# A change to a kernel

A Trainium2 kernel in raw Bass. Each change is traced through the code before it is run; then its result is given, and at the end why.

## The inputs

The reference program's inputs, by name, type and shape:

~~~text
x: float32 [256, 1024]
src: int32 [8192]
dst: int32 [8192]
L0_gnn_W_hh: float32 [2048, 1024]
L0_gnn_b_hh: float32 [1024]
L0_gnn_W_oo: float32 [2048, 1024]
L0_gnn_b_oo: float32 [1024]
L0_gnn_W_ho: float32 [2048, 1024]
L0_gnn_b_ho: float32 [1024]
L0_gnn_W_a: float32 [1024, 1]
L0_gnn_b_a: float32 [1]
L0_gnn_W_hn: float32 [2048, 1024]
L0_gnn_b_hn: float32 [1024]
L0_gnn_W_on: float32 [2048, 1024]
L0_gnn_b_on: float32 [1024]
L1_gnn_W: float32 [1024, 1024]
L1_gnn_a: float32 [1, 2048]
~~~

## The kernel

This version passes the check below. Parts that the changes do not touch are left out, as marked.

~~~python
from contextlib import ExitStack
import concourse.bass as bass
from concourse import mybir
P = 128
N = 256
D = 1024
E = 8192
NH = 64
E_HH, E_OO = 128, 640
E_ST = E_HH + E_OO
E_HO = E - E_ST
JH = E_HO // P
JS = JH // 2
JO = E_OO // P
# ... lines 15 to 21 stand in the diff
KC = D // P
NS = 4
NB = 4
SLOPE, EPS_L1, EPS_LN = 0.1, 1e-5, 1e-5
# ... lines 26 to 34 left out
def gnn_two_layers(nc, x, src, dst, W_hh, b_hh, W_oo, b_oo, W_ho, b_ho, W_a, b_a, W_hn, b_hn, W_on, b_on,
                   L1_W, L1_a, out):
    ctx = ExitStack()
    with ctx:
        def sb(name, shape, dt=F32, stack=ctx):
            return stack.enter_context(nc.sbuf_tensor(name, shape, dt))
        def sem(name):
            return ctx.enter_context(nc.semaphore(name))
        x_nat = sb("x_nat", [P, 2, D])
        xT_hi = sb("xT_hi", [P, KC, N], F32R)
        xT_lo = sb("xT_lo", [P, KC, N], F32R)
        before_lows = ExitStack()
        W_raw = sb("W_raw", [P, NS, 2, D], F32, before_lows)
        before_lows.close()
# ... lines 49 to 56 stand in the diff
        hi_3 = sb("hi_3", [P, D], F32R)
        ident = sb("ident", [P, P])
        irow = sb("irow", [P, N + 1])
        pcol = sb("pcol", [P, 2])
# ... lines 61 to 64 left out
        st_col = sb("st_col", [P, 2, 1 + JO], I32)
        st_colf = sb("st_colf", [P, 2, 1 + JO])
        keys = sb("keys", [P, NT, 3])
        steer = sb("steer", [1, NT + LAG, 4], I32)
        st_logit = sb("st_logit", [P, 1 + JO])
        part_f = sb("part_f", [P, 3, 1 + JO])
# ... lines 71 to 76 left out
        oh = sb("oh", [P, 2, 2, 2 * P], F32R)
# ... lines 78 to 82 left out
        small = sb("small", [P, 64])
        dots, dot_parts = (small[:, k:k + 4].rearrange("p (h k) -> p h k", h=2) for k in (34, 38))
        y_sums, less_mean, squares, rstd = (small[:, k:k + 4] for k in (46, 50, 54, 58))
        slopes = small[:, 14:16]
        eps_ln = sb("eps_ln", [P, 1])
        warm = sb("warm", [P, 2])
# ... lines 89 to 141 left out
        hi_01 = sb("hi_01", [P, 2, D], F32R, regions)
        behind_hi_01 = sb("behind_hi_01", [P, 2 * P], F32, regions)
        key_rows = sb("key_rows", [P, 2, NT * P], U8, regions)
        hi_2 = sb("hi_2", [P, D], F32R, regions)
        regions.close()
        last = ExitStack()
        PT = sb("PT", [P, 2, N], F32, last)
        zT_hi = sb("zT_hi", [P, KC, N], F32R, last)
        zT_lo = sb("zT_lo", [P, KC, N], F32R, last)
        z_both = sb("z_both", [P, KC, 2, 2, Q], F32R, last)
        x1 = sb("x1", [P, 2, D], F32, last)
        h1 = sb("h1", [P, 2, D], F32, last)
        y1 = sb("y1", [P, 2, D], F32, last)
        y2 = sb("y2", [P, 2, D], F32, last)
        bn_parts = sb("bn_parts", [Q, 2, D], F32R, last)
        pick_f = sb("pick_f", [Q, P + Q], F32, last)
# ... lines 158 to 164 stand in the diff
        ps = ctx.enter_context(nc.psum_tensor("ps", [P, 4096], F32))
        G0, G1 = ps[:, 0:2048], ps[:, 2048:4096]
        def flat(T, a=0, b=KC):
            return T[:, a:b, :].rearrange("p c n -> p (c n)")
        def row_of(t):
            return rows[:, t - 1, :] if t <= NR else last_rows[:]
        def bank(b):
            return ps[:, b * 512:(b + 1) * 512]
# ... lines 173 to 177 left out
        sources_in = [sem(f"sources_in{t}") for t in range(JO)]
        rows_in = [sem(f"rows_in{t}") for t in range(JO)]
# ... lines 180 to 184 left out
        biases_in = sem("biases_in")
        w_in = [sem(f"w_in{i}") for i in range(NS)]
        hi_made = sem("hi_made")
        lo_made = sem("lo_made")
        lo_pool = sem("lo_pool")
        chunk_used = sem("chunk_used")
# ... lines 191 to 194 left out
        act_step = sem("act_step")
        dve_step = sem("dve_step")
# ... lines 197 to 203 left out
        gathered = sem("gathered")
        reduced = sem("reduced")
# ... lines 206 to 208 left out
        scattered = sem("scattered")
# ... lines 210 to 214 left out
        squared = sem("squared")
        out_in = sem("out_in")
        stream = [("oo", W_oo, k) for k in range(0, 2 * KC, 2)]
        for k in range(0, KC, 2):
# ... lines 219 to 231 stand in the diff
            return chunks[n][0] != "hh"
# ... lines 233 to 241 stand in the diff
            return (len(in_ring(n)) - 1) % NB
# ... lines 243 to 263 stand in the diff
            return ACT_STAGES.index(s) + 1
        def dve_at(s):
            return DVE_STAGES.index(s) + 1
        block = ctx.enter_context(nc.Block())
        @block.sync
        def _(sp):
            def x_half(k):
                own = slice(k * D // 2, (k + 1) * D // 2)
                sp.dma_start(x_nat[:, :, own], x[:, own].rearrange("(h p) d -> p h d", p=P)).then_inc(x_in[k], 16)
            x_half(0)
            for n, (name, W, k) in enumerate(stream):
                if n >= NS:
                    last_of = 2 * (n - NS) + 1
                    if not split(last_of) or apart(last_of):
                        sp.wait_ge(chunk_used, last_of + 1)
                    else:
                        sp.wait_ge(lo_made, lo_count(last_of, False))
                    if lo_count(last_of, True):
                        sp.wait_ge(lo_pool, lo_count(last_of, True))
                sp.dma_start(W_raw[:, n % NS, :, :], W[k * P:(k + 2) * P, :].rearrange("(i p) d -> p i d", p=P)) \
# ... lines 284 to 286 left out
                if n == NS - 1:
                    sp.dma_start(bias_bc[:, 1, :], b_oo.partition_broadcast(P)).then_inc(biases_in, 16)
                    sp.dma_start(wa_bc[:], W_a.rearrange("d o -> (d o)").partition_broadcast(P)).then_inc(consts_in, 16)
                    sp.dma_start(ba_bc[:], b_a.partition_broadcast(P)).then_inc(consts_in, 16)
                    for to, b in ((bias_bc[:, 0, :], b_hh), (b_ho_bc[:], b_ho)):
                        sp.dma_start(to, b.partition_broadcast(P)).then_inc(biases_in, 16)
# ... lines 293 to 299 stand in the diff
            mine = [0]
            def link(ins):
                mine[0] += 1
                ins.then_inc(pool_done, 1)
                pool.wait_ge(pool_done, mine[0])
            ga = nc.gpsimd
            exact = dict(allow_small_or_imprecise_dtypes=True)
            ga.memset(eps_ln[:], EPS_LN).then_inc(eps_made, 1)
# ... lines 308 to 310 left out
            ga.iota(irow[:], pattern=[[1, N + 1]], base=0, channel_multiplier=0, **exact).then_inc(pool_done, 1)
# ... lines 312 to 329 left out
            def lows(a, b):
                for n in range(a, b):
                    if by_pool(n):
                        pool.wait_ge(hi_made, hi_count(n))
                        hi, lo = halves(n)
                        ga.tensor_tensor(lo, W_raw[:, n // 2 % NS, n % 2, :], hi.bitcast(F32), ALU.subtract) \
                          .then_inc(lo_pool, 1)
# ... lines 337 to 339 left out
            def add_targets(t):
                pool.wait_ge(sources_in[t - 1], 16)
                pool.indirect_dma_start(row_of(t), None, tab_dram[1], bass.IndirectOffsetOnAxis(st_col[:, 1, t:t + 1], 0),
                                        compute_op=ALU.add).then_inc(rows_in[t - 1], 16)
# ... lines 344 to 349 left out
            def ends(t):
                if t >= U:
                    pool.wait_ge(scattered, 1 + JO + t + 2 - U)
                pair = sc[:, t % U:t % U + 2, 0:2, :]
                link(ga.tensor_tensor(pair, irow[:, 1:Q + 1].unsqueeze(1).unsqueeze(1).broadcast_to([P, 2, 2, Q]),
                                      keys[:, t:t + 2, 0:2].unsqueeze(3).broadcast_to([P, 2, 2, Q]), ALU.subtract))
                ga.tensor_scalar(pair, pair, 0.0, None, ALU.is_equal).then_inc(ends_made, 1)
            pool.wait_ge(dve_step, dve_at("key_u8"))
            pool.dma_start(key_dram.rearrange("k t m -> t k m"), key_u8[:]).then_inc(keys_out, 16)
            pool.wait_ge(keys_out, 16)
            for a, b in ((0, 2), (2, NT)):
                if a:
                    pool.wait_ge(chunk_used, END["hh"])
                pool.dma_start(key_rows[:, :, a * P:b * P],
                               key_dram[:, a:b, :].rearrange("k t m -> k (t m)").partition_broadcast(P)) \
                                   .then_inc(keys_back if a else first_keys_back, 16)
            for q in range(2):
                for i, part in enumerate((xT_hi, xT_lo) if q == 0 else (xT_lo, xT_hi)):
# ... lines 368 to 376 stand in the diff
            ga.nop().then_inc(pick_made, 1)
            pool.wait_ge(biases_in, 112)
            ga.tensor_scalar(bias_bc[:, 1, :], bias_bc[:, 1, :], -1.0, None, ALU.mult).then_inc(less_target, 1)
            pool.wait_ge(pe_step, pe_at("x1T1"))
            ga.tensor_scalar(x1[:], x1[:], -1.0, None, ALU.add).then_inc(x1_less_one, 1)
        @block.scalar
        def _(act):
            sa = nc.scalar
# ... lines 385 to 391 left out
            def high(n):
                act.wait_ge(w_in[n // 2 % NS], 16 * (n // 2 // NS + 1))
                if len(in_ring(n)) > NB and not apart(n):
                    act.wait_ge(chunk_used, in_ring(n)[-1 - NB] + 1)
                sa.copy(halves(n)[0], W_raw[:, n // 2 % NS, n % 2, :]).then_inc(hi_made, 1)
            def highs(a, b):
                for n in range(a + NB, min(b + NB, len(chunks))):
                    high(n)
            def x_high(k):
                act.wait_ge(pe_step, pe_at(f"xT{k}"))
                sa.copy(flat(xT_hi, 4 * k, 4 * k + 4), G0[:, k * D:(k + 1) * D]).then_inc(act_step, 1)
            def places(k):
                own = slice(k * Q, (k + 1) * Q)
                sa.copy(place_no[:, own, :], irow[:, own].unsqueeze(2).broadcast_to([P, Q, JS])).then_inc(places_made, 1)
# ... lines 406 to 410 left out
            def static_onehots(k):
                act.wait_ge(st_dist_made, 2 * (1 + JO))
                sa.activation(st_oh[:, k, :, :], st_oh[:, k, :, :], ACT.Relu, bias=1.0, scale=-1.0).then_inc(st_oh_made, 1)
# ... lines 414 to 426 left out
            sa.copy(hh_x[:].rearrange("p k c n -> p (k c n)"), G0).then_inc(act_step, 1)
            high(10)
            high(11)
            act.wait_ge(dve_step, dve_at("ooA_out"))
# ... lines 431 to 443 left out
            act.wait_ge(chunk_used, END["ooB"])
            sa.copy(tabs[:, 1, :, :].rearrange("p h d -> p (h d)"), G0).then_inc(act_step, 1)
            act.wait_ge(act_step, act_at("ooB_out"))
# ... lines 447 to 449 left out
            def take(T, kind, b):
                sa.copy(T[:, kind, :, :].rearrange("p h n -> p (h n)"), bank(b)).then_inc(act_step, 1)
# ... lines 452 to 455 left out
            def table_high(tab, acc, a, b, f=0, width=D):
                for q in range(a, b):
                    r = (q % 2) * Q
                    sa.copy(tab[0:Q, q, f:f + width], acc[r:r + Q, (q // 2) * D + f:(q // 2) * D + f + width]) \
                        .then_inc(quarter_hi, 1)
            act.wait_ge(dve_step, dve_at("hoA_b"))
# ... lines 462 to 464 left out
            for n in range(END["hh"], END["hh"] + NB + 2):
                high(n)
            act.wait_ge(scattered, JO)
            take(S_log, 1, 2)
            act.wait_ge(scattered, 1 + JO)
# ... lines 470 to 478 stand in the diff
            table_high(B_tab, G1, 2, 4, 0, D // 2)
            act.wait_ge(chunk_used, END["hoB"])
            table_high(B_tab, G1, 2, 4, D // 2, D // 2)
            def distance(j):
                sa.activation(oh_dist[:, j % 2, :, :], key_rows[:, :, 2 * j * P:2 * (j + 1) * P], ACT.Abs,
                              bias=pcol[:, 1:2]).then_inc(dist_made, 1)
            def onehot(j):
                act.wait_ge(dist_made, j + 1)
                if j >= 2:
                    act.wait_ge(gathered, 2 * j - 2)
                sa.activation(oh[:, j % 2, :, :], oh_dist[:, j % 2, :, :], ACT.Relu, bias=1.0, scale=-1.0) \
                  .then_inc(oh_made, 1)
            def scale_ends(t):
                act.wait_ge(ends_made, t // 2 + 1)
                act.wait_ge(reduced, t + 1)
                sa.activation(sc[:, t % U, 2, :], sc[:, t % U, 1, :], ACT.Copy, scale=keys[:, t, 2:3]) \
# ... lines 495 to 497 left out
            onehot(0)
            act.wait_ge(keys_back, 16)
            distance(1)
            for j in range(1, NT // 2):
# ... lines 502 to 525 stand in the diff
            act.wait_ge(dve_step, dve_at("maxima"))
            for h in range(2):
                sa.activation(S_log[:, :, h, :], S_log[:, :, h, :], ACT.Exp, bias=small[:, h:h + 1]) \
                    .then_inc(act_step, 1)
            high(UX + 2)
            high(UX + 3)
            for s in range(2):
                act.wait_ge(pe_step, pe_at(f"zT{s}"))
                sa.copy(flat(zT_hi, 4 * s, 4 * s + 4), G0[:, 0:D]).then_inc(act_step, 1)
                act.wait_ge(act_step, act_at(f"zT{s}"))
                for q in range(2):
                    ins = sa.copy(z_both[:, 4 * s:4 * s + 4, q, q, :],
# ... lines 538 to 544 stand in the diff
            def root(a, b, nth):
# ... lines 546 to 558 stand in the diff
            sa.copy(y2[Q:P, 0, :], G1[0:Q, 0:D]).then_inc(act_step, 1)
            high(END["upd"] + 2)
            high(END["upd"] + 3)
            act.wait_ge(dve_step, dve_at("mean0"))
            deviation(0, x1[:, 0, :])
            root(0, 1, 1)
            high(END["upd"] + 4)
            x1_high(0, 0, KC // 2, "x1T0a")
            act.wait_ge(dve_step, dve_at("mean1"))
            deviation(1, x1[:, 1, :])
            root(1, 2, 2)
            high(END["upd"] + 5)
# ... lines 571 to 575 left out
            def h_copy(h, a, b):
                sa.copy(h1[:, h, a:b], G1[:, h * D + a:h * D + b]).then_inc(act_step, 1)
# ... lines 578 to 581 left out
            act.wait_ge(dve_step, dve_at("dots0"))
            h_copy(0, 0, D)
            act.wait_ge(dve_step, dve_at("dots1a"))
# ... lines 585 to 587 left out
            act.wait_ge(dve_step, dve_at("dots1"))
            powers(1)
            h_copy(1, 512, D)
            def positive(h, a, b):
                sa.activation(y1[:, h, a:b], G1[:, h * D + a:h * D + b], ACT.Relu).then_inc(act_step, 1)
            def exponential(h, a, b):
                sa.activation(y2[:, h, a:b], G1[:, h * D + a:h * D + b], ACT.Exp, scale=small[:, 6 + h:7 + h]) \
                    .then_inc(act_step, 1)
            act.wait_ge(pe_step, pe_at("hp0"))
            act.wait_ge(dve_step, dve_at("row_sums"))
            exponential(0, 0, D)
            positive(0, 0, D)
            for part, (a, b) in ((1, (0, 512)), (2, (512, D))):
                act.wait_ge(pe_step, pe_at(f"hp{part}"))
# ... lines 602 to 613 stand in the diff
            mine = [0]
            def link(ins):
                mine[0] += 1
                ins.then_inc(dve_done, 1)
                dve.wait_ge(dve_done, mine[0])
            said = [0]
            def stage(name):
                assert DVE_STAGES[said[0]] == name, name
                said[0] += 1
                v.nop().then_inc(dve_step, 1)
            def low(n):
                if not by_pool(n):
                    dve.wait_ge(hi_made, hi_count(n))
                    hi, lo = halves(n)
                    v.tensor_tensor(lo, W_raw[:, n // 2 % NS, n % 2, :], hi.bitcast(F32), ALU.subtract).then_inc(lo_made, 1)
            def lows(a, b):
                for n in range(a, b):
                    low(n)
            def x_low(k):
                own = (4 * k, 4 * k + 4)
                dve.wait_ge(act_step, act_at(f"xT{k}"))
# ... lines 635 to 698 left out
            dve.wait_ge(chunk_used, END["ooA"])
            dve.wait_ge(biases_in, 48)
# ... lines 701 to 734 left out
            def oo_logit(t):
                dve.wait_ge(rows_in[t - 1], 16)
                link(v.scalar_tensor_tensor(junk[:], row_of(t), 0.0, wa_bc[:], ALU.max, ALU.mult,
                                            accum_out=st_logit[:, t:t + 1]))
            def hh_logit():
                acc = G0[:, 0:D]
                dve.wait_ge(chunk_used, END["hh"])
                link(v.tensor_tensor(acc, acc, bias_bc[:, 0, :], ALU.add))
                link(v.scalar_tensor_tensor(junk[:], acc, 0.0, wa_bc[:], ALU.max, ALU.mult,
                                            accum_out=st_logit[:, 0:1]))
# ... lines 745 to 751 left out
            def static_operands(t, nth):
                if nth >= 2:
                    dve.wait_ge(scattered, nth - 1)
# ... lines 755 to 794 left out
            dve.wait_ge(act_step, act_at("C_hh"))
# ... lines 796 to 799 left out
            dve.wait_ge(chunk_used, END["hoA"])
# ... lines 801 to 808 left out
            dve.wait_ge(act_step, act_at("C_oo"))
# ... lines 810 to 818 left out
            static_operands(0, JO)
            lows(END["hh"] + NB, END["hoB"])
            for kind, sums in ((1, "L_oo"), (0, "L_hh")):
                dve.wait_ge(act_step, act_at(sums))
# ... lines 823 to 825 left out
            link(v.tensor_reduce(small[:, 44:46], top, AX, ALU.max))
            low_quarter(B_tab, G1, 4, 0, 2)
            low_quarter(B_tab, G1, 6, 2, 4, 0, D // 2)
# ... lines 829 to 841 stand in the diff
            dve.wait_ge(act_step, act_at("counts"))
            mean_logits(2)
            link(v.tensor_reduce(small[:, 2:4], S_log[:, 2, :, :], AX, ALU.max))
            link(v.tensor_tensor(small[:, 2:4], small[:, 2:4], small[:, 44:46], ALU.max))
            link(v.tensor_scalar(small[:, 0:2], small[:, 2:4], -1.0, None, ALU.mult))
            stage("maxima")
            for h in range(2):
                dve.wait_ge(act_step, act_at(f"soft{h}"))
                link(v.tensor_tensor(S_log[:, :, h, :], S_log[:, :, h, :], S_cnt[:, :, h, :], ALU.mult))
                link(v.tensor_tensor(S_log[:, 0, h, :], S_log[:, 0, h, :], S_log[:, 1, h, :], ALU.add))
                link(v.scalar_tensor_tensor(S_log[:, 0, h, :], S_log[:, 0, h, :], 1.0, S_log[:, 2, h, :],
                                            ALU.mult, ALU.add, accum_out=small[:, 4 + h:5 + h]))
            link(v.tensor_scalar(small[:, 6:8], small[:, 4:6], 0.0, None, ALU.is_equal))
            link(v.tensor_tensor(small[:, 4:6], small[:, 4:6], small[:, 6:8], ALU.add))
            link(v.reciprocal(small[:, 6:8], small[:, 4:6]))
            for h in range(2):
                link(v.tensor_scalar(S_log[:, 0, h, :], S_log[:, 0, h, :], small[:, 6 + h:7 + h], None, ALU.mult))
            stage("P")
            dve.wait_ge(pe_step, pe_at("PT"))
# ... lines 861 to 869 stand in the diff
                link(v.tensor_tensor(flat(zT_lo, *own), G0[:, 0:D], flat(zT_hi, *own).bitcast(F32), ALU.subtract))
                for q in range(2):
                    of = (slice(None), slice(*own), slice(q * Q, (q + 1) * Q))
                    link(v.tensor_copy(z_both[:, slice(*own), q, 1 - q, :], zT_lo[of]))
# ... lines 874 to 882 stand in the diff
                                            accum_out=y_sums[rows_of, 0:1]))
            def mean(h, name):
                link(v.tensor_scalar(less_mean[:, h:h + 1], y_sums[:, h:h + 1], -1.0 / D, None, ALU.mult))
                stage(name)
            def inverse(a, b, name):
                dve.wait_ge(act_step, act_at(name))
                link(v.reciprocal(rstd[:, a:b], deviations[:, a:b]))
            def normalise(dest, part, h):
                link(v.tensor_scalar(dest, part, less_mean[:, h:h + 1], rstd[:, h:h + 1], ALU.add, ALU.mult))
            def x1_low(h, a, b, name):
                dve.wait_ge(act_step, act_at(name))
# ... lines 894 to 898 left out
            dve.wait_ge(act_step, act_at("q0_low"))
            merge(G0[0:Q, D:2 * D], y2[0:Q, 0, :], slice(0, Q))
            dve.wait_ge(act_step, act_at("q1_low"))
# ... lines 902 to 907 left out
            dve.wait_ge(chunk_used, END["upd"])
            link(v.scalar_tensor_tensor(y1[:, 1, :], G1[:, D:2 * D], 0.0, x_nat[:, 1, :], ALU.max, ALU.add,
                                        accum_out=y_sums[:, 1:2]))
# ... lines 911 to 929 left out
            dve.wait_ge(pe_step, pe_at("h_0"))
# ... lines 931 to 939 left out
            dve.wait_ge(chunk_used, END["h1"])
# ... lines 941 to 948 left out
            for h in range(2):
                dve.wait_ge(act_step, act_at(f"exp{h}"))
# ... lines 951 to 956 left out
            link(v.reciprocal(small[:, 6:8], small[:, 4:6]))
            stage("row_sums")
            def elu_and_add(h, a, b, exp, relu, total):
                own = slice(a, b)
                dve.wait_ge(act_step, act_at(exp))
                link(v.scalar_tensor_tensor(y2[:, h, own], y2[:, h, own], 1.0, x1[:, h, own], ALU.min, ALU.add))
                dve.wait_ge(act_step, act_at(relu))
                link(v.scalar_tensor_tensor(y1[:, h, own], y1[:, h, own], small[:, 6 + h:7 + h], y2[:, h, own],
                                            ALU.mult, ALU.add, accum_out=total))
            dve.wait_ge(x1_less_one, 1)
            elu_and_add(0, 0, D, "h_exp0", "h_relu0", y_sums[:, 0:1])
            mean(0, "mean2")
            elu_and_add(1, 0, 512, "h_exp1", "h_relu1", y_sums[:, 2:3])
# ... lines 970 to 982 stand in the diff
            mm = nc.tensor.matmul
            said = [0]
            def stage(ins, name):
                assert PE_STAGES[said[0]] == name, name
                said[0] += 1
                ins.then_inc(pe_step, 1)
            def split_chunk(n):
                pe.wait_ge(lo_pool if by_pool(n) else lo_made, lo_count(n, by_pool(n)))
                return halves(n)
            def dense(a, b, acc, hi, lo, blocks, first, end):
                for n in range(a, b):
# ... lines 994 to 1001 left out
                    ins.then_inc(chunk_used, 1)
# ... lines 1003 to 1006 left out
            def last_of_hoB():
                for m, columns in ((0, (0, 512)), (1, (0,)), (1, (512,))):
                    for n in range(END["hh"] + NB, END["hoB"]):
# ... lines 1010 to 1016 left out
                        if columns == (512,):
                            ins.then_inc(chunk_used, 1)
# ... lines 1019 to 1029 left out
            def hh_dense(a, b):
                for n in range(a, b):
# ... lines 1032 to 1036 left out
                    ins.then_inc(chunk_used, 1)
# ... lines 1038 to 1040 left out
            def perm(s):
                pe.wait_ge(dve_step, dve_at(f"placed{s}"))
# ... lines 1043 to 1052 left out
            def scatter_static(t, nth):
# ... lines 1054 to 1059 left out
                ins.then_inc(scattered, 1)
# ... lines 1061 to 1063 left out
            pe.wait_ge(dve_step, dve_at("xT0"))
            x_dense(0, 3, G1, 0, END["ooA"])
            pe.wait_ge(setup_done, 1)
            pe.wait_ge(dve_step, dve_at("tot"))
# ... lines 1068 to 1071 left out
            pe.wait_ge(dve_step, dve_at("totals"))
# ... lines 1073 to 1078 left out
            pe.wait_ge(act_step, act_at("hh_x"))
            x_dense(END["ooA"], END["ooB"], G0)
            pe.wait_ge(dve_step, dve_at("ooA_out"))
            hoA_dense(16, 18)
            pe.wait_ge(act_step, act_at("ooB_out"))
# ... lines 1084 to 1088 left out
            pe.wait_ge(dve_step, dve_at("keys"))
# ... lines 1090 to 1095 left out
            pe.wait_ge(dve_step, dve_at("key_u8"))
# ... lines 1097 to 1100 left out
            pe.wait_ge(dve_step, dve_at("hoA_lo"))
            hoB = (G1, END["hh"], END["hoB"])
            x_dense(END["hh"], END["hh"] + 1, *hoB)
            pe.wait_ge(act_step, act_at("C_hh"))
# ... lines 1105 to 1109 left out
            x_dense(END["hh"] + 2, END["hh"] + 3, *hoB)
            scatter_static(5, 4)
            scatter_static(0, JO)
            x_dense(END["hh"] + 3, END["hh"] + NB, *hoB)
            last_of_hoB()
            pe.wait_ge(act_step, act_at("L_hh"))
# ... lines 1116 to 1118 left out
                return nc.values_load_multi_w_load_instructions(
                    steer[0:1, t, :], engines=(mybir.EngineType.PE,), min_val=0, max_val=3 * D,
                    skip_runtime_bounds_check_because="columns by their making")[1]
            def gather(t, sq, dq):
# ... lines 1123 to 1129 stand in the diff
                                 tab[:].rearrange("p q d -> p (q d)")[:, n * 512:][:, bass.ds(q, 512)],
                                 start=(k == 0), stop=(k == 1))
                ins.then_inc(gathered, 1)
            def scatter(t, column):
                pe.wait_ge(scaled, t + 1)
                ins = mm(G0[:, bass.ds(column.with_bounds(min_val=0, max_val=15 * Q), Q)],
# ... lines 1136 to 1142 stand in the diff
                gather(t, of_source, of_target)
                if t >= LAG:
                    scatter(t - LAG, column)
            def update(a, b, parts=(0, 1)):
                for n in range(a, b):
                    name, k = chunks[n]
                    (hi, lo, both), c = ((xT_hi, xT_lo, x_both), (zT_hi, zT_lo, z_both))[k // KC], k % KC
# ... lines 1150 to 1156 stand in the diff
                        for f in range(0, D, 512):
                            for W in (W1, W0):
                                ins = mm(acc[:, f:f + 512], both[:, c, q, :, :].rearrange("p k n -> p (k n)"),
                                         W[:, f:f + 512], start=first and W is W1, stop=final and W is W0)
                        if parts == (0,) and n == END["upd"] - 1:
                            stage(ins, "q1")
                    if q == 1 and 1 in parts:
                        for part, Ws in ((hi, (W1, W0)), (lo, (W1,))):
                            for f in range(0, D, 512):
                                for W in Ws:
                                    ins = mm(G1[:, D + f:D + f + 512], part[:, c, P:N], W[:, f:f + 512],
                                             start=first and part is hi and W is W1, stop=final and part is lo)
# ... lines 1169 to 1185 stand in the diff
                    pe.wait_ge(dve_step, dve_at("zT0"))
                for c in range(4):
                    for hs in range(2):
                        d = 4 * s + c
# ... lines 1190 to 1196 stand in the diff
                                            (G1[:, D:2 * D], 1, slice(0, P))):
# ... lines 1198 to 1204 stand in the diff
            update(END["hn"], END["upd"], (1,))
            def transpose_x1(h, a, b, ready, name):
                pe.wait_ge(dve_step, dve_at(ready))
                for c in range(a, b):
# ... lines 1209 to 1214 stand in the diff
                for part, Ws in ((xT_hi, (W1, W0)), (xT_lo, (W1,))):
                    for f in columns:
                        for W in Ws:
# ... lines 1218 to 1247 stand in the diff
            for hd in range(2):
                pe.wait_ge(dve_step, dve_at(f"ET{hd}"))
                for hs in range(2):
                    ins = mm(bank(1 + hs)[:, 0:1], PT[:, hd, hs * P:(hs + 1) * P], ones_f[:, 0:1],
# ... lines 1252 to 1254 left out
                for n in range(2):
                    if hd and n:
                        pe.wait_ge(act_step, act_at("h1_1"))
# ... lines 1258 to 1280 left out
~~~

## The check

Each version is built for the chip and then run in the instruction-level simulator with its race detector on. The run must end, and the outputs must be finite and agree with the reference within bounds. A version can fail by a data race, a semaphore race, a deadlock, NaN or inf, wrong values, a read of memory that it has not written, or a refusal by the build. The simulator fills memory that was never written with NaN and refuses most reads of bytes that still belong to an earlier tile.

## Change 1, to the kernel above

~~~diff
--- before.py
+++ after.py
@@ -15,7 +15,8 @@
 Q = 64
 NC = (N // Q) ** 2
 U = 8
-NT = -(-(JH + NC - 1) // 2) * 2
+NL = JH + NC - 1
+NT = -(-NL // 2) * 2
 LAG = 4
 NG = 3
 NR = 4
@@ -49,8 +50,14 @@
         lo_in_raw = sb("lo_in_raw", [P, NS, 2, D], F32R)
         W_hi = sb("W_hi", [P, NB, D], F32R)
         W_lo = sb("W_lo", [P, NB, D], F32R)
-        wa_bc = sb("wa_bc", [P, D])
-        bias_bc = sb("bias_bc", [P, 2, D])
+        before_hi_w = ExitStack()
+        wa_bc = sb("wa_bc", [P, D], F32, before_hi_w)
+        before_hi_w.close()
+        hi_w = sb("hi_w", [P, D], F32R)
+        before_hi_45 = ExitStack()
+        bias_bc = sb("bias_bc", [P, 2, D], F32, before_hi_45)
+        before_hi_45.close()
+        hi_45 = sb("hi_45", [P, 2, D], F32R)
         before_hi = ExitStack()
         b_ho_bc = sb("b_ho_bc", [P, D], F32, before_hi)
         before_hi.close()
@@ -158,7 +165,8 @@
         pick = sb("pick", [Q, P + Q], F32R, last)
         last.close()
         bn_rows = y2[0:Q]
-        hi_apart = [hi_01[:, 0, :], hi_01[:, 1, :], hi_2[:], hi_3[:]]
+        hi_apart = [hi_01[:, 0, :], hi_01[:, 1, :], hi_2[:], hi_3[:], hi_45[:, 0, :], hi_45[:, 1, :]]
+        hi_early = [hi_2[:], hi_3[:], hi_w[:], oh[:].rearrange("p a b c -> p (a b c)")]
         soft = junk[:].bitcast(F32)
         tab_dram = [nc.dram_tensor(f"table{k}_scratch", [N, D], F32, kind="Internal").ap() for k in range(2)]
         key_dram = nc.dram_tensor("key_rows_scratch", [2, NT, P], U8, kind="Internal").ap()
@@ -219,13 +227,13 @@
             stream += [("ho", W_ho, k), ("hh", W_hh, k)]
         stream += [("hh", W_hh, k) for k in range(KC, 2 * KC, 2)]
         stream += [("ho", W_ho, k) for k in range(KC, 2 * KC, 2)]
-        update_order = [("hn", 0), ("on", 0), ("hn", 2), ("on", 2), ("hn", 4), ("on", 4), ("hn", 6), ("hn", 8), ("on", 6),
+        update_order = [("hn", 0), ("on", 0), ("hn", 2), ("on", 2), ("on", 4), ("hn", 4), ("on", 6), ("hn", 6), ("hn", 8),
                         ("hn", 10), ("on", 8), ("hn", 12), ("on", 10), ("hn", 14), ("on", 12), ("on", 14)]
         stream += [(name, W_hn if name == "hn" else W_on, k) for name, k in update_order]
         stream += [("l1", L1_W, k) for k in range(0, KC, 2)]
         chunks = [(name, k + i) for name, _, k in stream for i in range(2)]
         END = {"ooA": 8, "ooB": 16, "hoA": 30, "hh": 40, "hoB": 48, "hn": 76, "upd": 80, "h1": 88}
-        UX = END["hoB"] + 2 * NB
+        UX = END["hoB"] + 2 * NB + 2
         def by_pool(n):
             return END["hoB"] <= n < UX
         def split(n):
@@ -233,9 +241,10 @@
         def late(n):
             return n >= END["upd"]
         def apart(n):
-            return END["hoB"] + NB <= n < UX or END["upd"] <= n < END["upd"] + 2
+            return END["hoB"] + NB <= n < UX or END["upd"] <= n < END["upd"] + 4
+        made = list(range(END["upd"] - 2)) + [END["upd"] + i for i in (0, 1, -2, -1)] + list(range(END["upd"] + 2, END["h1"]))
         def hi_count(n):
-            return sum(split(m) for m in range(n + 1))
+            return sum(split(m) for m in made[:made.index(n) + 1])
         def in_ring(n):
             return [m for m in range(n + 1) if split(m) and not apart(m)]
         def ring(n):
@@ -243,21 +252,21 @@
         def halves(n):
             in_place = lo_in_raw[:, n // 2 % NS, n % 2, :]
             if late(n):
-                return (hi_apart[2 + n - END["upd"]] if apart(n) else W_hi[:, ring(n), :]), in_place
+                return (hi_early[n - END["upd"]] if apart(n) else W_hi[:, ring(n), :]), in_place
             if apart(n):
                 return hi_apart[n - END["hoB"] - NB], in_place
             return W_hi[:, ring(n), :], W_lo[:, ring(n), :]
         def lo_count(n, pool):
-            return sum(split(m) and by_pool(m) == pool for m in range(n + 1))
+            return sum(split(m) and by_pool(m) == pool for m in made[:made.index(n) + 1])
         PE_STAGES = ["xT0", "xT1", "totals", "x_rowsT", "perm0", "perm1", "keysT", "hoB_0", "hoB_1", "PT", "zT0", "zT1", "q1",
                      "x1T0a", "x1T0b", "x1T1", "h_0", "h_1", "albc", "sums", "hp0", "hp1", "hp2"]
         ACT_STAGES = ["xT0", "xT1", "hh_x", "ooB_out", "C_hh", "C_oo", "L_oo", "L_hh", "counts", "parts", "soft0", "soft1", "zT0", "both0", "zT1",
                       "both1", "q0_low", "q1_low", "sd0", "x1T0a", "sd1", "x1T0b", "x1T1", "h1_0", "h1_1a",
-                      "exp0", "exp1", "h1_1", "h_exp0", "h_relu0", "h_exp1", "h_relu1", "h_exp2", "h_relu2", "sd2"]
+                      "exp0", "exp1", "h1_1", "h_exp0", "h_relu0", "h_exp1", "h_relu1", "h_exp2", "h_relu2", "sd2", "sd3", "out3"]
         DVE_STAGES = ["xT0", "xT1", "tot", "totals", "columns", "ooA_out", "placed0", "placed1", "keys", "key_u8", "hoA_b",
-                      "hoA_lo", "hoB_lo", "maxima", "P", "PT", "parts", "zT0",
+                      "hoA_lo", "hoB_lo", "maxima", "P", "PT", "zT0", "parts",
                       "zT1", "mean0", "x1_0a", "mean1", "x1T0a", "x1_0b", "x1_1", "x1T0b", "x1T1", "dots0", "dots1a", "al", "dots1",
-                      "ET0", "ET1", "row_sums", "mean2", "mean3", "square2", "out0", "out1"]
+                      "ET0", "ET1", "row_sums", "mean2", "mean3", "out0", "scale3", "out1"]
         def pe_at(s):
             return PE_STAGES.index(s) + 1
         def act_at(s):
@@ -293,7 +302,7 @@
             sp.wait_ge(dve_step, dve_at("out0"))
             sp.dma_start(out[0:P, :], y2[:, 0, :]).then_inc(out_in, 16)
             sp.wait_ge(dve_step, dve_at("out1"))
-            sp.dma_start(out[P:P + Q, :], y2[0:Q, 1, :]).then_inc(out_in, 16)
+            sp.dma_start(out[P:N, 0:512], y2[:, 1, 0:512]).then_inc(out_in, 16)
             sp.wait_ge(out_in, 48)
         @block.gpsimd
         def _(pool):
@@ -368,9 +377,9 @@
                     ga.tensor_copy(x_both[:, :, q, i, :], part[:, :, q * Q:(q + 1) * Q]).then_inc(both_made, 1)
             for t in range(0, NT, 2):
                 ends(t)
-                if t % 8 == 0 and 8 <= t <= 64:
-                    lows(END["hoB"] + t // 8 - 1, END["hoB"] + t // 8)
-            pool.wait_ge(gathered, NT)
+                if t % 6 == 2 and 8 <= t <= 62:
+                    lows(END["hoB"] + t // 6 - 1, END["hoB"] + t // 6)
+            pool.wait_ge(gathered, NL)
             link(ga.memset(pick_f[:], 0.0))
             for r in (0, Q // 2):
                 link(ga.memset(pick_f[r:r + 1, 0:P], 1.0))
@@ -470,9 +479,6 @@
             take(S_log, 0, 0)
             for n in range(END["hh"] + NB + 2, END["hoB"]):
                 high(n)
-            for k in range(2):
-                act.dma_start(bias_bc[:, k, :], L1_a[0, k * D:(k + 1) * D].partition_broadcast(P)) \
-                   .then_inc(biases_in, 16)
             act.wait_ge(pe_step, pe_at("hoB_0"))
             table_high(B_tab, G1, 0, 2)
             act.wait_ge(pe_step, pe_at("hoB_1"))
@@ -502,24 +508,24 @@
                 onehot(j)
                 if j + 1 < NT // 2:
                     distance(j + 1)
-                if j % 4 == 2 and END["hoB"] + j // 4 < UX:
-                    high(END["hoB"] + j // 4)
+                if j % 3 == 2 and END["hoB"] + j // 3 < UX:
+                    high(END["hoB"] + j // 3)
                 if j >= 2:
                     scale_ends(2 * j - 4)
                     scale_ends(2 * j - 3)
-            for t in range(NT - 4, NT):
+            for t in range(NT - 4, NL):
                 scale_ends(t)
-            act.wait_ge(gathered, NT)
+            act.wait_ge(gathered, NL)
             for k, b in enumerate((b_hn, b_on)):
                 act.dma_start(bn_rows[:, k, :], b.partition_broadcast(Q)).then_inc(biases_in, 16)
-            act.wait_ge(scattered, 1 + JO + NT)
+            act.wait_ge(scattered, 1 + JO + NL)
             for q in range(2):
                 ins = sa.copy(S_cnt[q * Q:(q + 1) * Q, 2, :, :],
                               G0[0:Q, 0:D].rearrange("p (h q n) -> p q h n", h=2, n=N)[:, q, :, :])
             ins.then_inc(act_step, 1)
             act.wait_ge(pick_made, 1)
             sa.copy(pick[:], pick_f[:])
-            act.wait_ge(biases_in, 112)
+            act.wait_ge(biases_in, 80)
             sa.copy(bn_parts[:], bn_rows).then_inc(act_step, 1)
             high(UX)
             high(UX + 1)
@@ -538,7 +544,18 @@
                                   zT_hi[:, 4 * s:4 * s + 4, q * Q:(q + 1) * Q])
                 ins.then_inc(act_step, 1)
                 highs(UX + 2 * s, UX + 2 * s + 2)
-            highs(UX + 4, END["upd"] + 2 - NB)
+            act.wait_ge(chunk_used, UX)
+            for k in range(2):
+                act.dma_start(bias_bc[:, k, :], L1_a[0, k * D:(k + 1) * D].partition_broadcast(P)) \
+                   .then_inc(biases_in, 16)
+            def warm_up(func, to):
+                sa.activation(warm[:, to:to + 1], eps_ln[:, 0:1], func)
+            warm_up(ACT.Sqrt, 0)
+            highs(UX + 4, END["upd"] - NB - 2)
+            high(END["upd"])
+            high(END["upd"] + 1)
+            high(END["upd"] - 2)
+            high(END["upd"] - 1)
             def deviation(h, waste):
                 sa.activation(waste, y1[:, h, :], ACT.Square, bias=less_mean[:, h:h + 1], accum_out=squares[:, h:h + 1]) \
                     .then_inc(squared, 1)
@@ -546,13 +563,10 @@
                 act.wait_ge(squared, nth)
                 sa.activation(deviations[:, a:b], squares[:, a:b], ACT.Sqrt, bias=eps_ln[:, 0:1], scale=1.0 / D) \
                     .then_inc(act_step, 1)
-            def warm_up(func, to):
-                sa.activation(warm[:, to:to + 1], eps_ln[:, 0:1], func)
             def x1_high(h, a, b, stage_of):
                 act.wait_ge(pe_step, pe_at(stage_of))
                 sa.copy(xT_hi[:, a:b, h * P:(h + 1) * P],
                         G0[:, h * D + a * P:h * D + b * P].rearrange("p (c n) -> p c n", n=P)).then_inc(act_step, 1)
-            warm_up(ACT.Sqrt, 0)
             act.wait_ge(chunk_used, END["hn"])
             sa.copy(y2[0:Q, 0, :], G0[Q:P, D:2 * D]).then_inc(act_step, 1)
             act.wait_ge(pe_step, pe_at("q1"))
@@ -602,12 +616,17 @@
                 exponential(1, a, b)
                 positive(1, a, b)
             warm_up(ACT.Sqrt, 0)
+            act.wait_ge(dve_step, dve_at("mean2"))
+            deviation(0, h1[:, 0, :])
+            root(0, 1, 3)
             act.wait_ge(dve_step, dve_at("mean3"))
             deviation(1, h1[:, 1, :])
-            act.wait_ge(dve_step, dve_at("square2"))
-            root(0, 2, 3)
-            act.wait_ge(dve_step, dve_at("out1"))
-            act.dma_start(out[P + Q:N, :], y2[Q:P, 1, :]).then_inc(out_in, 16)
+            root(1, 2, 4)
+            act.wait_ge(dve_step, dve_at("scale3"))
+            sa.activation(y2[:, 1, 512:D], y1[:, 1, 512:D], ACT.Identity, bias=small[:, 10:11], scale=rstd[:, 1:2]) \
+                .then_inc(act_step, 1)
+            act.wait_ge(act_step, act_at("out3"))
+            act.dma_start(out[P:N, 512:D], y2[:, 1, 512:D]).then_inc(out_in, 16)
         @block.vector
         def _(dve):
             v = nc.vector
@@ -829,13 +848,13 @@
             low_quarter(B_tab, G1, 8, 2, 4, D // 2, D // 2)
             stage("hoB_lo")
             def reduce_tile(t):
-                acc = ps[:, (1 + t % NG) * D:(2 + t % NG) * D]
+                acc = ps[:, (1 + (t + 2) % NG) * D:(2 + (t + 2) % NG) * D]
                 dve.wait_ge(gathered, t + 1)
                 v.scalar_tensor_tensor(acc, acc, 0.0, wa_bc[:], ALU.max, ALU.mult,
                                        accum_out=keys[:, t, 2:3]).then_inc(reduced, 1)
-            for t in range(NT):
+            for t in range(NL):
                 reduce_tile(t)
-            dve.wait_ge(scattered, 1 + JO + NT)
+            dve.wait_ge(scattered, 1 + JO + NL)
             for q in range(2):
                 link(v.tensor_copy(S_log[q * Q:(q + 1) * Q, 2, :, :],
                                    G0[Q:P, 0:D].rearrange("p (h q n) -> p q h n", h=2, n=N)[:, q, :, :]))
@@ -861,9 +880,6 @@
             link(v.tensor_copy(PT[:].rearrange("p h n -> p (h n)"), bank(0)))
             stage("PT")
             lows(UX, UX + NB)
-            dve.wait_ge(act_step, act_at("parts"))
-            link(v.tensor_tensor(bn_parts[Q // 2:Q], bn_rows[Q // 2:Q], bn_parts[Q // 2:Q].bitcast(F32), ALU.subtract))
-            stage("parts")
             for s in range(2):
                 dve.wait_ge(act_step, act_at(f"zT{s}"))
                 own = (4 * s, 4 * s + 4)
@@ -874,9 +890,15 @@
                 dve.wait_ge(act_step, act_at(f"both{s}"))
                 stage(f"zT{s}")
                 lows(UX + NB + 2 * s, UX + NB + 2 * s + 2)
+                if s == 0:
+                    link(v.tensor_tensor(bn_parts[Q // 2:Q], bn_rows[Q // 2:Q], bn_parts[Q // 2:Q].bitcast(F32),
+                                         ALU.subtract))
+                    stage("parts")
             link(v.tensor_tensor(S_cnt[:, 0, :, :], S_cnt[:, 0, :, :], S_cnt[:, 1, :, :], ALU.add))
             link(v.tensor_tensor(S_cnt[:, 0, :, :], S_cnt[:, 0, :, :], S_cnt[:, 2, :, :], ALU.add))
-            lows(UX + NB + 4, END["upd"] + 2)
+            lows(UX + NB + 4, END["upd"] - 2)
+            lows(END["upd"], END["upd"] + 2)
+            lows(END["upd"] - 2, END["upd"])
             def merge(acc, part, rows_of):
                 link(v.tensor_tensor(acc, acc, part, ALU.add))
                 link(v.scalar_tensor_tensor(y1[rows_of, 0, :], acc, 0.0, x_nat[rows_of, 0, :], ALU.max, ALU.add,
@@ -970,13 +992,13 @@
             elu_and_add(1, 512, D, "h_exp2", "h_relu2", y_sums[:, 3:4])
             link(v.tensor_tensor(y_sums[:, 1:2], y_sums[:, 2:3], y_sums[:, 3:4], ALU.add))
             mean(1, "mean3")
-            link(v.scalar_tensor_tensor(h1[:, 0, :], y1[:, 0, :], less_mean[:, 0:1], y1[:, 0, :], ALU.add, ALU.mult,
-                                        accum_out=squares[:, 0:1]))
-            stage("square2")
-            inverse(0, 2, "sd2")
+            inverse(0, 1, "sd2")
             normalise(y2[:, 0, :], y1[:, 0, :], 0)
             stage("out0")
-            normalise(y2[:, 1, :], y1[:, 1, :], 1)
+            inverse(1, 2, "sd3")
+            link(v.tensor_scalar(small[:, 10:11], less_mean[:, 1:2], rstd[:, 1:2], None, ALU.mult))
+            stage("scale3")
+            normalise(y2[:, 1, 0:512], y1[:, 1, 0:512], 1)
             stage("out1")
         @block.tensor
         def _(pe):
@@ -1123,7 +1145,7 @@
                 pe.wait_ge(oh_made, t // 2 + 1)
                 if t >= NG:
                     pe.wait_ge(reduced, t - NG + 1)
-                acc = ps[:, (1 + t % NG) * D:(2 + t % NG) * D]
+                acc = ps[:, (1 + (t + 2) % NG) * D:(2 + (t + 2) % NG) * D]
                 for k, (tab, q) in enumerate(((A_tab, sq), (B_tab, dq))):
                     for n in range(2):
                         ins = mm(acc[:, n * 512:(n + 1) * 512], oh[:, t // 2 % 2, k, t % 2 * P:(t % 2 + 1) * P],
@@ -1136,7 +1158,7 @@
                          sc[:, t % U, 1:3, :].rearrange("p r n -> p (r n)"), sc[:, t % U, 0, :],
                          start=False, stop=False, skip_group_check=True)
                 ins.then_inc(scattered, 1)
-            for t in range(NT):
+            for t in range(NL):
                 of_source, of_target, column, _ = load(t)
                 if t == 0:
                     pe.wait_ge(dve_step, dve_at("hoB_lo"))
@@ -1150,7 +1172,7 @@
                     W1, W0 = split_chunk(n)
                     first, final = k == 0, k == 2 * KC - 1
                     if n == END["hoB"] + 2:
-                        pe.wait_ge(reduced, NT)
+                        pe.wait_ge(reduced, NL)
                     q = 0 if name == "hn" else 1
                     acc = ps[:, (2 + 2 * q) * 512:(4 + 2 * q) * 512]
                     if 0 in parts:
@@ -1169,17 +1191,18 @@
                     if 1 in parts:
                         ins.then_inc(chunk_used, 1)
             pe.wait_ge(both_made, 4)
-            pe.wait_ge(reduced, NT - (NT - 1) % NG)
+            pe.wait_ge(reduced, NL - (NL + 1) % NG)
             update(END["hoB"], END["hoB"] + 2)
-            for t in range(NT - LAG, NT):
+            for t in range(NL - LAG, NL):
                 scatter(t, load(t + LAG)[2])
-            update(END["hoB"] + 2, UX)
+            update(END["hoB"] + 2, UX - 1)
             pe.wait_ge(dve_step, dve_at("P"))
             for hs in range(2):
                 for hd in range(2):
                     ins = nc.tensor.transpose(bank(0)[:, hs * N + hd * P:hs * N + (hd + 1) * P],
                                               S_log[:, 0, hd, hs * P:(hs + 1) * P], ident[:])
             stage(ins, "PT")
+            update(UX - 1, UX)
             pe.wait_ge(dve_step, dve_at("PT"))
             for s in range(2):
                 if s == 1:
@@ -1190,7 +1213,7 @@
                         ins = mm(G0[:, c * N:(c + 1) * N], x_nat[:, hs, d * P:(d + 1) * P], PT[:, hs, :],
                                  start=(hs == 0), stop=(hs == 1))
                 stage(ins, f"zT{s}")
-                update(UX + 2 * s, UX + 2 * s + 2)
+                update(UX + 3 * s, UX + 3 * s + 3)
                 if s == 1:
                     pe.wait_ge(dve_step, dve_at("parts"))
                     for acc, k, columns in ((G0[:, D:2 * D], 0, slice(Q, Q + P)), (G1[:, 0:D], 1, slice(Q, Q + P)),
@@ -1198,7 +1221,7 @@
                         for f in range(0, D, 512):
                             mm(acc[:, f:f + 512], pick[:, columns], bn_parts[:, k, f:f + 512], start=False, stop=False,
                                skip_group_check=True)
-            update(UX + 4, 70)
+            update(UX + 6, 70)
             pe.wait_ge(dve_step, dve_at("zT1"))
             update(70, END["hn"])
             update(END["hn"], END["upd"], (0,))
@@ -1209,6 +1232,9 @@
                     ins = nc.tensor.transpose(G0[:, h * D + c * P:h * D + (c + 1) * P], x1[:, h, c * P:(c + 1) * P],
                                               ident[:])
                 stage(ins, name)
+            def keep_busy(times):
+                for _ in range(times):
+                    mm(bank(3), zT_hi[:, 0, 0:P], flat(zT_hi, 0, 2), start=True, stop=True, skip_group_check=True)
             def h_chunk(n, m, columns):
                 W1, W0 = split_chunk(n)
                 c = n - END["upd"]
@@ -1218,30 +1244,33 @@
                             ins = mm(G1[:, m * D + f:m * D + f + 512], part[:, c, m * P:(m + 1) * P], W[:, f:f + 512],
                                      start=(c == 0 and part is xT_hi and W is W1), stop=(c == KC - 1 and part is xT_lo))
                 return ins
-            both = END["upd"] + 6
+            pe.wait_ge(dve_step, dve_at("mean0"))
+            keep_busy(6)
             transpose_x1(0, 0, KC // 2, "x1_0a", "x1T0a")
+            keep_busy(9)
             pe.wait_ge(dve_step, dve_at("x1T0a"))
-            for n in range(END["upd"], both):
+            for n in range(END["upd"], END["h1"]):
                 if n == END["upd"] + KC // 2:
                     pe.wait_ge(dve_step, dve_at("x1T0b"))
-                h_chunk(n, 0, (0, 512))
+                ins = h_chunk(n, 0, (0, 512))
+                if n == END["h1"] - 1:
+                    stage(ins, "h_0")
                 if n == END["upd"] + 1:
                     transpose_x1(0, KC // 2, KC, "x1_0b", "x1T0b")
-                if n == END["upd"] + 2:
+                if n == END["upd"] + 3:
                     transpose_x1(1, 0, KC, "x1_1", "x1T1")
             pe.wait_ge(dve_step, dve_at("x1T1"))
-            for n in range(END["upd"], both):
+            for n in range(END["upd"], END["upd"] + NB):
                 h_chunk(n, 1, (0, 512)).then_inc(chunk_used, 1)
-            for n in range(both, END["h1"]):
-                ins = h_chunk(n, 0, (0, 512))
-            stage(ins, "h_0")
-            for n in range(both, END["h1"]):
+            for n in range(END["upd"] + NB, END["h1"]):
                 ins = h_chunk(n, 1, (0,))
             stage(ins, "h_1")
-            for n in range(both, END["h1"]):
+            for n in range(END["upd"] + NB, END["h1"]):
                 h_chunk(n, 1, (512,)).then_inc(chunk_used, 1)
+            keep_busy(5)
             pe.wait_ge(dve_step, dve_at("al"))
             stage(mm(G0[:, 0:N], ones_f[:], y2[:, 0, 0:N], start=True, stop=True), "albc")
+            keep_busy(8)
             def hp(hs, n, hd):
                 return mm(G1[:, hs * D + n * 512:hs * D + (n + 1) * 512], PT[:, hd, hs * P:(hs + 1) * P],
                           h1[:, hd, n * 512:(n + 1) * 512], start=(hd == 0), stop=(hd == 1))
~~~

### Trace

1. Hunks in order.
- NL = JH+NC-1 = 58+15 = 73, NT = 74.
- `hi_w` over `wa_bc`, `hi_45` over `bias_bc`; `hi_apart` grows to 6; new `hi_early` = hi_2, hi_3, hi_w, oh.
- update order, UX = 58, `apart` = 52..57 and 80..83, `made`, `hi_count`, `lo_count`, stage lists.
- sp stores out[P:N, 0:512].
- Pool `lows` every 6 tiles; waits on NL.
- Act: L1_a load moved, `high` every 3 pairs, `biases_in` 80, early Sqrt warm-up, order 80, 81, 78, 79; new tail with sd2, sd3, out3.
- DVE: PSUM slot (t+2)%3, "parts" after "zT0", lows order, new tail.
- PE: slot, NL, split of updates, `keep_busy`, h loop order.

2. Space. `wa_bc` and `hi_w` are both 4 KiB, `bias_bc` and `hi_45` both 8 KiB, and each first stack closes before its partner is allocated. NT is unchanged, so `key_rows` and later offsets keep their sizes. Growth is nil. `oh` is 2·2·256 = 1024 = D elements of F32R, so the flattened view fits a chunk.

3. Is 73 tiles enough? Sixteen groups over 7424 edges need at most floor((7424+16·127)/128) = 73. Tile 73 is never needed. Act's loop reaches `scale_ends(69)` at j=36, then 70, 71, 72. PE scatters 69..72 using `load(t + LAG)` up to row 76 of 78. Pool `ends(72)` waits for scattered 72, and 79 arrive. No unwritten `keys[:, 73, 2]` is read by a printed line.

4. PSUM slots. Tile 0 goes to slot 2 (banks 6,7), tile 1 to banks 2,3, tile 2 to banks 4,5. Tile 0 waits for "hoB_lo", which follows the low quarters of G1. Before `update(48, 50)` (hn, banks 2,3) PE waits for reduced 73-74%3 = 71. The last tile in banks 2,3 is t=70, so 71 reductions cover it. Chunk 50 (on) waits for `reduced` 73. The slot expression agrees in gather and reduce.

5. High and low schedule of 48..57. Act: j = 2, 5, ..., 29 gives 48..57; j=32 gives 58, excluded. Pool: t = 8, 14, ..., 62 gives 48..57. At t=62 Pool waits for high(57), which needs gathered 56 in onehot(29); ends up to 63 were already made, so it does not cycle. Chunk 56 comes from stream 28, whose load waits for lo_pool 2 (Pool at t=14, high(49) at j=5). Chunks 52..57 have lows in place, and `apart(last_of)` makes the reload wait for `chunk_used`: stream 32 waits for 58.

6. Is `bias_bc` still read when high(56) writes `hi_45`? Its printed reader, `hh_logit`, precedes the "hoB_lo" stage as its sums feed the static scatter; PE's gathers wait for "hoB_lo" and Act at j=26 has waited for gathered 50. The reader near the left-out lines after `biases_in` 48 belongs to ooA, earlier still. The return load is issued after `act.wait_ge(chunk_used, UX)`, so PE has finished 56 and 57, and PE in turn waited for Pool's lows.

7. `biases_in`: 48 from sp, 32 from b_hn and b_on gives 80, then L1_a gives 112. At Act's wait for 80 the L1_a loads are not yet issued by that same queue, so nothing else can meet it. Pool waits for 112 after `pick_made`, and no cycle arises. Consumers of L1_a in the dots are left out.

8. Updates. Order from 48: hn0, on0, hn2, on2, on4, hn4, on6, hn6, hn8, hn10, on8, hn12, on10, hn14, on12, on14. Chunks 48..63 have k below 8. PE does 50..56, PT, 57, then 58..60 and 61..63 after zT0 and zT1, then 64..69 (k 8..11, needing only zT0), then 70 on after "zT1". First and last k stay at the ends. Chunk 57 writes banks 4..7 while DVE copies bank 0: separate banks. high(62) needs chunk_used 59, given by update(58) after zT0; low(62) follows "zT0" on DVE and PE needs it only in s=1. It flows.

9. "parts" lost its own wait. It now follows `act_at("both0")`, which is later than "parts" on the same counter, so bn_parts is written. PE waits for "parts" after update(61..63).

10. Late order. Act: `highs(62, 74)` gives 66..77, then 80, 81, 78, 79. DVE: lows 66..77, 80, 81, 78, 79. `made` has the same order, so counts match. Stream 43 waits for lo of 79, whose count includes 80 and 81; stream 40 needs only lo of 73. No cycle.

11. hi_early. high(80) and high(81) write hi_2 and hi_3 after high(77) waited for chunk_used 74, beyond 54 and 55. high(82) writes over `wa_bc`: its last reductions precede "maxima", which Act awaits. high(83) writes `oh` after `act.wait_ge(gathered, NL)`. For 84..87 the fourth-back ring entries are 76..79, so they need chunk_used 77..80, all from the update phase.

12. h loop. PE takes 80..87 for m=0, x1T0b after 81, x1T1 after 83. Could low(83) stand behind x1T1 on DVE? Those DVE lines are left out; Act's printed high(82), high(83) come before mean0, which makes lows early plausible. The stage order x1T0a, x1T0b, x1T1, h_0, h_1 holds. chunk_used adds 4+4, reaching 88. m=1 closes bank 6 at "h_1" and bank 7 afterwards.

13. `keep_busy` writes bank 3 with start. The first run is after "mean0", when Act's and DVE's reads of G0[:, D:2D] are done. Later x1T1 transposes use banks 2,3 on the same engine, and matmuls write in issue order per the Trainium skill's PSUM page. The runs after h_1 follow PE's wait for "x1T1". Later printed users of G0 are bank 0 (albc) and banks 1,2 (sums). `zT_hi` is written, is F32R, and 512 columns fill one bank exactly.

14. Tail. `deviation(0, h1[:, 0, :])` overwrites an operand of every hp product: does hp still read it? Act's loop already waited for "hp2", which is last in the list. squared counts 3 and 4 match the roots. sd2, sd3, out3 and mean2, mean3, out0, scale3, out1 match the lists. y·rstd + less_mean·rstd equals the old form. small[:, 10:11] is clear of the printed slices. DVE writes y2[:, 1, 0:512], Act the other half after scale3, when the elu reads are linked. out_in reaches 48.

15. Forecast. No printed line fails. The riskiest new accesses are hi_45 over bias_bc, whose return load is closed by `act.wait_ge(chunk_used, UX)`, and keep_busy's bank 3, first closed by the wait for "mean0". Residual doubt lies in the left-out DVE lows of 82..87 and users of L1_a. The version is expected to pass.

Verdict before the run: it passes the check (chance of passing: 77 in 100).

### Result

The version passed the check. It also gave the right result on a Trainium2 chip.

## Why change 1 passed

A near version failed with a data race:

~~~text
RaceCondition: Single-core race (core 0)
READ(W_lo) without proper synchronization with prior op WRITE(W_lo) which is DVE instruction #269, but this READ is only synchronized with DVE instructions through #267.
Prior Instruction I-1734 : DVE TensorTensor wait:S[hi_made]>=63 out=[dt.float32r@W_lo_set:[[4096, 128], [1, 1024]]] in=[dt.float32@W_raw_set+6144:[[8192, 128], [1, 1024]], dt.float32@W_hi_set:[[4096, 128], [1, 1024]]] op=AluOpType.subtract  update:S[lo_made]++1
[cut]
~~~

From that version to this one:

~~~diff
--- before.py
+++ after.py
@@ -243,6 +243,7 @@
         def apart(n):
             return END["hoB"] + NB <= n < UX or END["upd"] <= n < END["upd"] + 4
+        made = list(range(END["upd"] - 2)) + [END["upd"] + i for i in (0, 1, -2, -1)] + list(range(END["upd"] + 2, END["h1"]))
         def hi_count(n):
-            return sum(split(m) for m in range(n + 1))
+            return sum(split(m) for m in made[:made.index(n) + 1])
         def in_ring(n):
             return [m for m in range(n + 1) if split(m) and not apart(m)]
@@ -257,5 +258,5 @@
             return W_hi[:, ring(n), :], W_lo[:, ring(n), :]
         def lo_count(n, pool):
-            return sum(split(m) and by_pool(m) == pool for m in range(n + 1))
+            return sum(split(m) and by_pool(m) == pool for m in made[:made.index(n) + 1])
         PE_STAGES = ["xT0", "xT1", "totals", "x_rowsT", "perm0", "perm1", "keysT", "hoB_0", "hoB_1", "PT", "zT0", "zT1", "q1",
                      "x1T0a", "x1T0b", "x1T1", "h_0", "h_1", "albc", "sums", "hp0", "hp1", "hp2"]
~~~

The reordered tail is the easiest place to break. Act issues `high(END["upd"])`, `high(END["upd"] + 1)`, then 78 and 79. DVE's `lows` calls follow the same order: 80, 81, 78, 79. `hi_made` and `lo_made` are bare counters, so a wait proves a chunk ready only if its value is at least that chunk's place in production order. `made` lists that order, and both count functions sum over `made[:made.index(n) + 1]`.

The near version summed over `range(n + 1)`. For chunk 78 that gives 63 split chunks (79 less 16 "hh"), the `hi_made` value of 63 in the message. But high(80) is the 63rd and high(78) the 65th. On the low side, 10 Pool chunks come off: PE waits for 53, which low(80) meets, while low(78) is the 55th. The message shows the same gap of two: the write is #269, and the read is synchronised only through #267. Its operand `W_raw_set+6144` is slot 3, half 0, which fits chunk 78, so the unnamed read is likely PE's use of that low half.

With `made` the waits become 65 and 55. The sync load of stream 43, which waits on the low of 79, rises from 54 to 56. The rule comes from the code, and the message confirms it. The version also gave the right result on a chip.

The trace in hindsight. Step 10 decided it: "`made` has the same order, so counts match." Step 15 names other accesses as riskiest, though the near version broke at the counts step 10 had checked. Step 12 left the DVE lows of 82 to 87 to unseen lines, and step 7 left the L1_a consumers there. The pass settles that neither stops this version. Step 4's 71, step 7's 48, 80 and 112, and step 3's 72 and 79 recount correctly.

To carry over. When two engines produce items in a new order, each behind its own counting semaphore, check that every wait value counts items in that production order, including the loads that reuse the source buffer.
